# A change to a kernel

A Trainium2 kernel in raw Bass. Each change is traced through the code before it is run; then its result is given, and at the end why.

## The inputs

From the reference program:

~~~python
kernel_name = 'mk_flamingo_gated_d1_seqx_r2_3557a7'
~~~

The reference program's inputs, by name, type and shape:

~~~text
x: float32 [16, 512, 512]
ctx_1024: float32 [16, 512, 512]
g_xattn: float32 [1]
g_ffn: float32 [1]
L0_xattn_Wq: float32 [512, 1024]
L0_xattn_Wk: float32 [512, 1024]
L0_xattn_Wv: float32 [512, 1024]
L0_xattn_Wo: float32 [1024, 512]
L0_ffn_W_r: float32 [512, 512]
L0_ffn_W_k: float32 [512, 512]
L0_ffn_W_v: float32 [512, 512]
L0_ffn_mu_r: float32 [512]
L0_ffn_mu_k: float32 [512]
~~~

## The kernel

This version passes the check below. Parts that the changes do not touch are left out, as marked.

~~~python
from contextlib import ExitStack
import concourse.bass as bass
from concourse import mybir
F32 = mybir.dt.float32
F32R = mybir.dt.float32r
ALU = mybir.AluOpType
ACT = mybir.ActivationFunctionType
P = 128
HEAD = 64
WINDOW = 128
EPS = 1e-5
MASKED = -1e30
LARGEST = 3e38
HI, LO = 0, 1
PRODUCTS = ((HI, HI), (HI, LO), (LO, HI))
TILES = 4
KEYS_OF = [range(max(i - 1, 0), min(i + 2, TILES)) for i in range(TILES)]
FIRST = [sum(len(KEYS_OF[a]) for a in range(i)) for i in range(TILES)]
BLOCKS = sum(len(k) for k in KEYS_OF)
GROUPS = [(0, 4, 1), (4, 4, 2), (8, 2, 3)]
def wait_alone(eng, sem, value, passed):
    eng.wait_ge(sem, value)
    eng.sem_inc(passed, 1)
def block_of(q, k):
    return FIRST[q] + k - KEYS_OF[q][0]
PAIRS = 8
# ... lines 27 to 79 stand in the diff
        def ps(name, shape):
            return es.enter_context(nc.psum_tensor(name, shape, F32))
        def sem(name):
            return es.enter_context(nc.semaphore(name))
        w = {n: sb(f"w{n}_parts", [P, 2, DT, E], F32R) for n in "qkv"}
# ... lines 85 to 91 stand in the diff
        low_half = sb("low_half", [HEAD, TILES * P])
        out_sb = sb("out_sb", [P, 2, TILES * P])
        band = sb("band", [P, 3 * P])
        ident = sb("ident", [P, P])
        neg_max = sb("neg_max", [P, 8])
        sums = sb("sums", [P, 8])
        inv_sums = sb("inv_sums", [P, 8])
        stats = sb("stats", [P, TILES, 6])
        mean_var = sb("mean_var", [P, TILES, 2])
        var_eps = sb("var_eps", [P, TILES])
        rstd = sb("rstd", [P, TILES])
        minus_half = sb("minus_half", [P, 1])
        job_ps = [ps(f"job{i}", [P, 512]) for i in range(2)]
        score_ps = [ps(f"score{i}", [P, 512]) for i in range(2)]
        tr_ps = [ps(f"tr{i}", [P, 512]) for i in range(2)]
        out_ps = [ps(f"out{i}", [P, 512]) for i in range(2)]
        dve_passed = sem("dve_passed")
        pool_passed = sem("pool_passed")
        filled = sem("filled")
        const_done = sem("const_done")
        w_loaded = [sem(f"w_loaded{i}") for i in range(4)]
        w_hi = sem("w_hi")
        w_lo = sem("w_lo")
        in_loaded = {n: [sem(f"{n}_loaded{i}") for i in range(2)] for n in ("ctx", "x")}
        ln_step = sem("ln_step")
        rstd_ready = sem("rstd_ready")
        x_normed = sem("x_normed")
        job_full = sem("job_full")
        job_hi = sem("job_hi")
        job_done = sem("job_done")
        scored = sem("scored")
        masked = sem("masked")
        exped = sem("exped")
        inverted = sem("inverted")
        normed = sem("normed")
        tr_full = sem("tr_full")
        tr_hi = sem("tr_hi")
        tr_done = sem("tr_done")
        pv_full = sem("pv_full")
        pv_half = sem("pv_half")
        pv_done = sem("pv_done")
        stored = [sem(f"stored{i}") for i in range(2)]
        def job_value(b, job):
            if b is None:
                return HEAD_JOBS.index(job) + 1
            return len(LOOP_JOBS) * b + (len(HEAD_JOBS) + LOOP_JOBS.index(job) + 1)
        def job_bank(b, job):
            n = HEAD_JOBS.index(job) if b is None else len(HEAD_JOBS) + LOOP_JOBS.index(job)
# ... lines 140 to 147 stand in the diff
        stage = probs[:, :, :].rearrange("p h n -> p (h n)")[:, 0:4 * 512].rearrange("p (s n) -> p s n", s=4)
        block = es.enter_context(nc.Block())
        @block.sync
        def _(sp):
            def load(b, name, t):
                src = (ctx_in if name == "ctx" else x)[b, t]
                sp.dma_start(raw[name][:, t % 2, :], src).then_inc(in_loaded[name][t % 2], 16)
            def load_second(name, b_jobs, b, prefix):
                for t in (2, 3):
                    sp.wait_ge(job_full, job_value(b_jobs, prefix + (name, t - 2)))
                    load(b, name, t)
            for name, t in INPUT_JOBS[:4]:
                load(0, name, t)
            for c, (n, d, half) in enumerate(chunks):
                if c >= 4:
                    sp.wait_ge(w_lo, c - 3)
                src = {"q": wq, "k": wk, "v": wv}[n][d, :, half * 512:(half + 1) * 512]
                sp.dma_start(stage[:, c % 4, :], src).then_inc(w_loaded[c % 4], 16)
                if c == 1:
                    load_second("ctx", None, 0, ())
                if c == 3:
                    load_second("x", None, 0, ())
            for s in stored:
                sp.sem_inc(s, 16)
            def store(b, pair):
                sp.wait_ge(pv_done, pair_value(b, pair, 2, 2) + 2)
                sp.dma_start(heads_out[b, :, :, pair, :].rearrange("t p n -> p t n"),
                             out_sb[:, pair % 2, :].rearrange("p (t n) -> p t n", n=P)).then_inc(stored[pair % 2], 16)
            def batch(b, last):
                if not last:
                    for name, t in INPUT_JOBS[:4]:
                        sp.wait_ge(job_full, len(LOOP_JOBS) * b + (len(HEAD_JOBS) - len(NEXT_JOBS) + NEXT_JOBS.index(("x", 3)) + 1))
                        load(b + 1, name, t)
                for pair in range(PAIRS):
                    if pair == PAIRS - 3 and not last:
                        load_second("ctx", b, b + 1, ("next",))
                    if pair == PAIRS - 2 and not last:
                        load_second("x", b, b + 1, ("next",))
                    store(b, pair)
            with sp.Fori(0, batches - 1) as b:
                batch(b, False)
            sp.wait_ge(job_full, len(LOOP_JOBS) * (batches - 1) + len(HEAD_JOBS))
            for c in range(TILES):
                sp.dma_start(staged[:, c, :], wo[c]).then_inc(staged_loaded[c], 16)
            batch(batches - 1, True)
            for s in stored:
                sp.wait_ge(s, 16 * (1 + batches * PAIRS // 2))
        @block.tensor
        def _(pe):
            def input_job(b, job, src_b):
                name, t = job[-2:]
                value = job_value(b, job)
                bank = job_bank(b, job)
                if b is not None or HEAD_JOBS.index(job) >= 2:
                    pe.wait_ge(job_done, value - 2)
                if name == "ctx":
                    pe.wait_ge(in_loaded["ctx"][t % 2], 32 * src_b + 16 * (t // 2 + 1))
                else:
                    pe.wait_ge(x_normed, TILES * src_b + t + 1)
                for d in range(DT):
                    last = pe.transpose(bank[:, d * P:(d + 1) * P], raw[name][:, t % 2, d * P:(d + 1) * P], ident[:, :])
                last.then_inc(job_full, 1)
            def project(b, job, half=None):
                name, pair = job[-2:]
                bank = job_bank(b, job)
                if half != 1:
                    pe.wait_ge(job_done, job_value(b, job) - 2)
                src = inT["x" if name == "q" else "ctx"]
                steps = [(d, a, c) for d in range(DT) for a, c in PRODUCTS]
                n = len(steps) // 2
                for s in {None: range(2 * n), 0: range(n), 1: range(n, 2 * n)}[half]:
                    d, a, c = steps[s]
                    last = pe.matmul(bank[:, :], w[name][:, a, d, pair * P:(pair + 1) * P], src[:, c, d, :],
                                     start=s == 0, stop=s == 2 * n - 1)
                if half != 0:
                    last.then_inc(job_full, 1)
            def project_v(b, job):
                g, t = job[-2:]
                bank = job_bank(b, job)
# ... lines 227 to 234 stand in the diff
                if (b is not None) or i > 0:
                    pe.wait_ge(masked, pair_value(b, pair, 8, 2 * i))
                keys = slice(KEYS_OF[i][0] * P, (KEYS_OF[i][-1] + 1) * P)
                n = len(KEYS_OF[i]) * P
                s = pair % 2
                for a, c in PRODUCTS:
                    for h in range(2):
                        rows = slice(h * HEAD, (h + 1) * HEAD)
                        last = pe.matmul(score_ps[h][:, 0:n], qT[rows, s, a, i * P:(i + 1) * P], kT[rows, s, c, keys],
                                         start=(a, c) == (HI, HI), stop=(a, c) == (LO, HI))
                last.then_inc(scored, 1)
            def transposes(b, pair, g):
                first, n, q = GROUPS[g]
                for h in range(2):
                    m = 2 * g + h
                    pe.wait_ge(tr_done, pair_value(b, pair, 6, m + 1))
                    pe.wait_ge(normed, pair_value(b, pair, 8, 2 * q + h + 1))
                    for j in range(n):
                        last = pe.transpose(tr_ps[h][:, j * P:(j + 1) * P],
                                            probs[:, h, (first + j) * P:(first + j + 1) * P], ident[:, :])
                    last.then_inc(tr_full, 1)
            def times_v(b, pair, h):
                pe.wait_ge(pv_done, pair_value(b, pair, 2, h + 1))
# ... lines 258 to 266 stand in the diff
                    span = slice(at, at + 2 * (len(qs) - 1) + 1, 2)
                    assert [block_of(q, k) for q in qs] == [at + 2 * n for n in range(len(qs))]
                    out = out_ps[h][:, qs[0] * P:(qs[-1] + 1) * P]
                    pe.matmul(out.rearrange("p (n m) -> p n m", m=P),
                              v[:, k, head, :, :].rearrange("p a d -> p (a d)"), pT[:, h, HI, span, :],
                              start=k == 0, stop=False, skip_group_check=True)
                    last = pe.matmul(out[0:HEAD].rearrange("p (n m) -> p n m", m=P), v[:, k, head, HI, :], pT[:, h, LO, span, :],
                                     start=False, stop=k == TILES - 1, skip_group_check=True)
                last.then_inc(pv_full, 1)
            pe.wait_ge(const_done, 3)
            for job in INPUT_JOBS:
                input_job(None, job, 0)
            pe.wait_ge(job_done, job_value(None, ("x", 3)))
            pe.wait_ge(w_lo, len(chunks) // 2)
            project(None, ("q", 0))
            project(None, ("k", 0))
            project(None, ("q", 1))
            project(None, ("k", 1))
            pe.wait_ge(job_done, job_value(None, ("k", 0)))
            for t in range(TILES):
                scores(None, 0, t)
                project_v(None, v_jobs(0)[t])
            pe.wait_ge(w_lo, len(chunks))
            def batch(b, last):
                for k in range(1, PAIRS + 1):
                    for kind, what, *half in step(k, last):
                        if kind == "turn":
                            transposes(b, k - 1, what)
                        elif kind == "values":
# ... lines 296 to 302 stand in the diff
                                pe.wait_ge(job_done, job_value(b, later))
                            scores(b, k, what)
                        elif kind != "job":
                            pass
                        elif what[-2] in inT:
                            input_job(b, what, b + 1)
                        elif what[-2] in ("q", "k"):
                            if what == ("next", "q", 0):
                                pe.wait_ge(job_done, job_value(b, ("next", "x", 3)))
                            if what == ("next", "k", 0) and half[0] == 0:
# ... lines 313 to 338 stand in the diff
                    act.wait_ge(tr_full, pair_value(b, pair, 6, 2 * g + h + 1))
                    act.activation(pT[:, h, HI, first:first + n, :], tr_ps[h][:, 0:n * P].rearrange("p (n m) -> p n m", m=P),
                                   ACT.Copy).then_inc(tr_hi, 1)
            def exps(b, pair, i):
                for h in range(2):
                    c = 2 * i + h
                    act.wait_ge(masked, pair_value(b, pair, 8, c + 1))
                    act.activation(probs[:, h, score_span(i)], probs[:, h, score_span(i)], ACT.Exp,
                                   bias=neg_max[:, c:c + 1], scale=-1.0, accum_out=sums[:, c:c + 1]).then_inc(exped, 1)
            def half(b, pair, h):
                act.wait_ge(pv_full, pair_value(b, pair, 2, h + 1))
                act.wait_ge(pv_done, pair_value(b, pair, 2, h) + 2)
                act.activation(low_half[:, :], out_ps[h][HEAD:P, :], ACT.Copy).then_inc(pv_half, 1)
            half_way = len(chunks) // 2
            qk_at = {half_way + 2 + 3 * n: job for n, job in enumerate(qk_jobs(0) + qk_jobs(1))}
            for c, (n, d, hf) in enumerate(chunks):
                if c < len(INPUT_JOBS):
                    hi_part(None, HEAD_JOBS[c])
                act.wait_ge(w_loaded[c % 4], 16 * (c // 4 + 1))
                act.activation(w[n][:, HI, d, hf * 512:(hf + 1) * 512], stage[:, c % 4, :], ACT.Copy).then_inc(w_hi, 1)
                if c in qk_at:
                    hi_part(None, qk_at[c])
            for t in range(TILES):
                exps(None, 0, t)
                hi_part(None, v_jobs(0)[t])
            def batch(b, last):
                for k in range(1, PAIRS + 1):
                    units = step(k, last)
                    for n, (kind, what, *half_of) in enumerate(units):
                        if kind == "turn":
                            tr_parts(b, k - 1, what)
                        elif kind == "values":
# ... lines 371 to 392 stand in the diff
                    dve.wait_ge(tr_hi, pair_value(b, pair, 6, 2 * g + h + 1))
                    dve.tensor_tensor(pT[:, h, LO, first:first + n, :], tr_ps[h][:, 0:n * P].rearrange("p (n m) -> p n m", m=P),
                                      pT[:, h, HI, first:first + n, :].bitcast(F32), ALU.subtract).then_inc(tr_done, 1)
            def mask(b, pair, i):
                wait_alone(dve, scored, pair_value(b, pair, 4, i + 1), dve_passed)
                n = len(KEYS_OF[i]) * P
                at = (KEYS_OF[i][0] - (i - 1)) * P
                for h in range(2):
                    c = 2 * i + h
                    nc.vector.tensor_tensor_reduce(
                        out=probs[:, h, score_span(i)], in0=score_ps[h][:, 0:n], in1=band[:, at:at + n],
                        scale=-(HEAD ** -0.5), scalar=LARGEST, op0=ALU.add, op1=ALU.min,
                        accum_out=neg_max[:, c:c + 1]).then_inc(masked, 1)
            def invert(b, pair, i):
                dve.wait_ge(exped, pair_value(b, pair, 8, 2 * i + 2))
                dve.reciprocal(inv_sums[:, 2 * i:2 * i + 2], sums[:, 2 * i:2 * i + 2]).then_inc(inverted, 1)
            def add_halves(b, pair, h):
                if h == 0:
                    n = pair // 2 if b is None else PAIRS // 2 * b + pair // 2
                    dve.wait_ge(stored[pair % 2], 16 * n + 16)
                dve.wait_ge(pv_half, pair_value(b, pair, 2, h + 1))
                dve.tensor_tensor(out_sb[h * HEAD:(h + 1) * HEAD, pair % 2, :], out_ps[h][0:HEAD, :], low_half[:, :],
                                  ALU.add).then_inc(pv_done, 1)
            def ln_stats(b, t):
                base = 3 * TILES * b + 3 * t
                dve.wait_ge(in_loaded["x"][t % 2], 32 * b + 16 * (t // 2 + 1))
                dve.bn_stats(stats[:, t, :], raw["x"][:, t % 2, :]).then_inc(ln_step, 1)
                wait_alone(dve, ln_step, base + 1, dve_passed)
                dve.bn_aggr(mean_var[:, t, :], stats[:, t, :]).then_inc(ln_step, 1)
                dve.wait_ge(ln_step, base + 2)
                dve.tensor_scalar(var_eps[:, t:t + 1], mean_var[:, t, 1:2], EPS, None, ALU.add).then_inc(ln_step, 1)
            def ln_apply(b, t):
                dve.wait_ge(rstd_ready, TILES * b + t + 1)
                dve.tensor_scalar(raw["x"][:, t % 2, :], raw["x"][:, t % 2, :], mean_var[:, t, 0:1], rstd[:, t:t + 1],
                                  ALU.subtract, ALU.mult).then_inc(x_normed, 1)
            dve.wait_ge(const_done, 3)
            for s in (tr_done, pv_done):
                dve.sem_inc(s, 2)
            for t in range(2):
                ln_stats(0, t)
            for t in range(2):
                ln_apply(0, t)
            half_way = len(chunks) // 2
            qk_at = {half_way + 2 + 3 * n: job for n, job in enumerate(qk_jobs(0) + qk_jobs(1))}
            for c, (n, d, hf) in enumerate(chunks):
                if c < len(INPUT_JOBS):
                    if c == 6:
                        for t in (2, 3):
                            ln_stats(0, t)
                        for t in (2, 3):
                            ln_apply(0, t)
                    lo_part(None, HEAD_JOBS[c])
                dve.wait_ge(w_hi, c + 1)
                part = w[n][:, :, d, hf * 512:(hf + 1) * 512]
                dve.tensor_tensor(part[:, LO, :], stage[:, c % 4, :], part[:, HI, :].bitcast(F32),
                                  ALU.subtract).then_inc(w_lo, 1)
                if c in qk_at:
                    lo_part(None, qk_at[c])
            dve.wait_ge(w_lo, len(chunks))
            for t in range(TILES):
                mask(None, 0, t)
                if t > 0:
                    invert(None, 0, t - 1)
                    lo_part(None, v_jobs(0)[t - 1])
            invert(None, 0, TILES - 1)
            lo_part(None, v_jobs(0)[-1])
            def batch(b, last):
                for k in range(1, PAIRS + 1):
                    units = step(k, last)
# ... lines 462 to 469 stand in the diff
                            lo_part(b, what)
                        elif kind == "scores":
                            mask(b, k, what)
                            if what > 0:
                                invert(b, k, what - 1)
                        elif kind == "stats":
# ... lines 476 to 483 stand in the diff
        @block.gpsimd
        def _(pool):
            pool.memset(minus_half[:, :], -0.5).then_inc(filled, 1)
            pool.memset(ident[:, :], 0.0).then_inc(filled, 1)
            pool.memset(band[:, :], 0.0).then_inc(filled, 1)
            pool.wait_ge(filled, 3)
            def ln_rstd(b, t):
                pool.wait_ge(ln_step, 3 * TILES * b + 3 * (t + 1))
                pool.tensor_tensor(out=rstd[:, t:t + 1], in0=var_eps[:, t:t + 1], in1=minus_half[:, 0:1],
                                   op=ALU.pow).then_inc(rstd_ready, 1)
            def normalise(b, pair, i):
                wait_alone(pool, inverted, pair_value(b, pair, 4, i + 1), pool_passed)
                for h in range(2):
                    c = 2 * i + h
                    pool.tensor_scalar(probs[:, h, score_span(i)], probs[:, h, score_span(i)], inv_sums[:, c:c + 1], 1.0,
                                       ALU.mult, ALU.mult).then_inc(normed, 1)
            pool.affine_select(out=ident[:, :], in_=ident[:, :], compare_op=ALU.not_equal, fill=1.0, base=0,
                               pattern=[[-1, P]], channel_multiplier=1).then_inc(const_done, 1)
            pool.affine_select(out=band[:, 0:P], in_=band[:, 0:P], compare_op=ALU.is_ge, fill=MASKED,
                               base=WINDOW - P, pattern=[[1, P]], channel_multiplier=-1).then_inc(const_done, 1)
            pool.affine_select(out=band[:, 2 * P:], in_=band[:, 2 * P:], compare_op=ALU.is_ge, fill=MASKED,
                               base=WINDOW - P, pattern=[[-1, P]], channel_multiplier=1).then_inc(const_done, 1)
            for t in range(TILES):
                ln_rstd(0, t)
            for i in range(TILES):
                normalise(None, 0, i)
            def batch(b, last):
                for k in range(1, PAIRS + 1):
                    units = step(k, last)
# ... lines 513 to 524 stand in the diff
def channel_mix(nc, x, heads_in, wo, w_r, w_k, w_v, mu_r, mu_k, g_attn, g_mix, out, staged, w_loaded):
    batches = x.shape[0]
    D = x.shape[3]
    DT = D // P
    ET = wo.shape[0]
    N = TILES * P
    assert batches % 2 == 0 and batches >= 4 and DT == TILES
    with ExitStack() as es:
        def sb(name, shape, dt=F32):
            return es.enter_context(nc.sbuf_tensor(name, shape, dt))
        def ps(name, shape):
            return es.enter_context(nc.psum_tensor(name, shape, F32))
        def sem(name):
            return es.enter_context(nc.semaphore(name))
        wo_p = sb("wo_parts", [P, 2, ET, D], F32R)
        wT = {n: sb(f"w{n}T", [P, 2, DT, D], F32R) for n in "krv"}
        heads_raw = sb("heads_raw", [P, 2, ET, P])
        heads_p = sb("heads_parts", [P, 2, 2, ET, P], F32R)
        x1 = sb("x1", [P, 2, TILES, D])
        xn = sb("xn", [P, TILES, D])
        xnT = sb("xnT", [P, DT, N + 2])
        mixT = {n: sb(f"mix_{n}T", [P, 2, DT, N], F32R) for n in "kr"}
        shifted = sb("shifted", [P, 2, N])
        mixed = sb("mixed", [P, 2, N])
        relu = sb("relu", [P, 2, N])
        actT = sb("actT", [P, 2, DT, N], F32R)
        gate = staged
        mu = {n: sb(f"mu_{n}_col", [P, DT]) for n in "kr"}
        one_minus_mu = {n: sb(f"one_minus_mu_{n}", [P, DT]) for n in "kr"}
        tanh_g = sb("tanh_g", [P, 2])
        ident = sb("ident2", [P, P])
        minus_half = sb("minus_half2", [P, 1])
        stats = sb("stats2", [P, TILES, 6])
        mean_var = sb("mean_var2", [P, TILES, 2])
        var_eps = sb("var_eps2", [P, TILES])
        rstd = sb("rstd2", [P, TILES])
        proj_ps = [ps(f"proj{i}", [P, 512]) for i in range(2)]
        tr_ps = [ps(f"tr2_{i}", [P, 512]) for i in range(2)]
        mix_ps = [ps(f"mix{i}", [P, 512]) for i in range(TILES)]
        dve_passed = sem("dve_passed2")
        pool_passed = sem("pool_passed2")
        filled = sem("filled2")
        const_done = sem("const_done2")
        small_loaded = sem("small_loaded")
        small_done = sem("small_done")
        tanh_done = sem("tanh_done")
        w_turned = sem("w_turned")
        w_hi = sem("w_hi2")
        w_lo = sem("w_lo2")
        heads_loaded = [sem(f"heads_loaded{i}") for i in range(2)]
        heads_hi = sem("heads_hi")
        heads_lo = sem("heads_lo")
        x_loaded = [sem(f"x_tile_loaded{t}") for t in range(TILES)]
# ... lines 578 to 599 left out
        chunks = [("o", e) for e in range(ET)] + [(n, d) for n in "krv" for d in range(DT)]
        EARLY = 8
        MIXES = [(n, d) for n in "kr" for d in range(DT)]
        def split_chunk(c):
            n, i = chunks[c]
            if n == "o":
                return [wo_p[:, a, i, :] for a in (HI, LO)]
            return [wT[n][:, a, :, i * P:(i + 1) * P] for a in (HI, LO)]
# ... lines 608 to 619 left out
        def _(sp):
# ... lines 621 to 632 left out
            for i, g in enumerate((g_attn, g_mix)):
                sp.dma_start(tanh_g[:, i:i + 1], g.rearrange("(a n) -> a n", a=1).to_broadcast([P, 1])).then_inc(small_loaded, 16)
            for c, (n, i) in enumerate(chunks[4:], start=4):
# ... lines 636 to 665 left out
        def _(pe):
            def products(bank, left, right, count):
                n = 0
                for i in range(count):
                    for a, c in PRODUCTS:
                        last = pe.matmul(bank[:, :], left(a, i), right(c, i), start=n == 0, stop=n == 3 * count - 1)
                        n += 1
                return last
# ... lines 674 to 679 left out
            def turn(b, t):
# ... lines 681 to 683 left out
                for d in range(DT):
                    last = pe.transpose(tr_ps[t % 2][:, d * P:(d + 1) * P], xn[:, t, d * P:(d + 1) * P], ident[:, :])
                last.then_inc(tr_full, 1)
            def k_product(b, c):
# ... lines 688 to 690 left out
                products(mix_ps[c], lambda a, i: wT["k"][:, a, i, c * P:(c + 1) * P], lambda e, i: mixT["k"][:, e, i, :],
                         DT).then_inc(k_full, 1)
            def r_product(b, t):
# ... lines 694 to 696 left out
                products(mix_ps[t], lambda a, i: mixT["r"][:, a, i, t * P:(t + 1) * P], lambda e, i: wT["r"][:, e, i, :],
                         DT).then_inc(r_full, 1)
            def v_product(b, t):
# ... lines 700 to 702 left out
                products(mix_ps[t], lambda a, i: actT[:, a, i, t * P:(t + 1) * P], lambda e, i: wT["v"][:, e, i, :],
                         DT).then_inc(v_full, 1)
            def turn_chunk(c):
# ... lines 706 to 708 left out
                for d in range(DT):
                    last = pe.transpose(tr_ps[c % 2][:, d * P:(d + 1) * P], staged[:, c % 4, d * P:(d + 1) * P], ident[:, :])
                last.then_inc(w_turned, 1)
            pe.wait_ge(const_done, 1)
            pe.wait_ge(heads_lo, 2)
            for e in range(ET):
                pe.wait_ge(w_lo, e + 1)
                for t in range(2):
                    for n, (a, c) in enumerate(PRODUCTS):
                        last = pe.matmul(proj_ps[t][:, :], heads_p[:, t, a, e, :], wo_p[:, c, e, :],
                                         start=e == 0 and n == 0, stop=e == ET - 1 and n == 2)
                    if e == ET - 1:
                        last.then_inc(proj_full, 1)
# ... lines 722 to 728 left out
            for t in range(TILES):
                turn(0, t)
# ... lines 731 to 734 left out
            def batch(two, parity, has_next, has_second):
# ... lines 736 to 742 left out
                if has_next:
                    for t in range(TILES):
                        turn(b + 1, t)
# ... lines 746 to 749 left out
        def _(act):
            def heads_part(b, t):
# ... lines 752 to 754 left out
                act.activation(heads_p[:, t % 2, HI, :, :], heads_raw[:, t % 2, :, :], ACT.Copy).then_inc(heads_hi, 1)
            def turned(b, t):
                act.wait_ge(tr_full, TILES * b + (t + 1))
                act.activation(xnT[:, :, 1 + t * P:1 + (t + 1) * P], tr_ps[t % 2][:, :].rearrange("p (d n) -> p d n", n=P),
                               ACT.Copy).then_inc(tr_done, 1)
            def mix_part(b, m):
                n, d = MIXES[m]
                act.wait_ge(mix_ready, 2 * TILES * b + (m + 1))
                act.activation(mixT[n][:, HI, d, :], mixed[:, m % 2, :], ACT.Copy).then_inc(mix_hi, 1)
# ... lines 764 to 767 left out
            def act_part(b, c):
                act.wait_ge(squared, TILES * b + (c + 1))
                act.activation(actT[:, HI, c, :], relu[:, c % 2, :], ACT.Copy).then_inc(act_hi, 1)
# ... lines 771 to 773 left out
            def chunk_hi(c):
# ... lines 775 to 778 left out
                act.activation(split_chunk(c)[HI], chunk_source(c), ACT.Copy).then_inc(w_hi, 1)
# ... lines 780 to 824 left out
        def _(dve):
# ... lines 826 to 830 left out
            def statistics(b, parity, t):
                n = 3 * TILES * b
                dve.wait_ge(x1_ready, TILES * b + (t + 1))
                dve.bn_stats(stats[:, t, :], x1[:, parity, t, :]).then_inc(ln_step, 1)
                wait_alone(dve, ln_step, n + (3 * t + 1), dve_passed)
                dve.bn_aggr(mean_var[:, t, :], stats[:, t, :]).then_inc(ln_step, 1)
                dve.wait_ge(ln_step, n + (3 * t + 2))
                dve.tensor_scalar(var_eps[:, t:t + 1], mean_var[:, t, 1:2], EPS, None, ALU.add).then_inc(ln_step, 1)
            def normalise(b, parity, t):
                dve.wait_ge(rstd_ready, TILES * b + (t + 1))
                dve.tensor_scalar(xn[:, t, :], x1[:, parity, t, :], mean_var[:, t, 0:1], rstd[:, t:t + 1],
                                  ALU.subtract, ALU.mult).then_inc(xn_ready, 1)
# ... lines 843 to 849 left out
            def mix_part(b, m):
                n, d = MIXES[m]
                dve.wait_ge(mix_hi, 2 * TILES * b + (m + 1))
                dve.tensor_tensor(mixT[n][:, LO, d, :], mixed[:, m % 2, :], mixT[n][:, HI, d, :].bitcast(F32),
                                  ALU.subtract).then_inc(mix_lo, 1)
# ... lines 855 to 857 left out
            def act_part(b, c):
                dve.wait_ge(act_hi, TILES * b + (c + 1))
                dve.tensor_tensor(actT[:, LO, c, :], relu[:, c % 2, :], actT[:, HI, c, :].bitcast(F32),
                                  ALU.subtract).then_inc(act_lo, 1)
# ... lines 862 to 874 left out
            def chunk_lo(c):
                dve.wait_ge(w_hi, c + 1)
                hi, lo = split_chunk(c)
                dve.tensor_tensor(lo, chunk_source(c), hi.bitcast(F32), ALU.subtract).then_inc(w_lo, 1)
            for t in range(2):
                dve.wait_ge(heads_hi, t + 1)
                dve.tensor_tensor(heads_p[:, t, LO, :, :], heads_raw[:, t, :, :], heads_p[:, t, HI, :, :].bitcast(F32),
                                  ALU.subtract).then_inc(heads_lo, 1)
# ... lines 883 to 890 left out
            for t in range(TILES):
                normalise(0, 0, t)
# ... lines 893 to 899 left out
            def batch(two, parity, has_next, has_second):
                b = 2 * two + parity
                for t in range(TILES):
                    square(b, t)
                    if has_next and t >= 1:
                        normalise(b + 1, 1 - parity, t - 1)
# ... lines 906 to 909 left out
                if has_next:
                    normalise(b + 1, 1 - parity, TILES - 1)
# ... lines 912 to 925 left out
        def _(pool):
            def heads_part(b, t):
                pool.wait_ge(heads_hi, TILES * b + (t + 1))
                pool.tensor_tensor(out=heads_p[:, t % 2, LO, :, :], in0=heads_raw[:, t % 2, :, :],
                                   in1=heads_p[:, t % 2, HI, :, :].bitcast(F32), op=ALU.subtract).then_inc(heads_lo, 1)
# ... lines 931 to 972 left out
def build(nc, x, ctx_in, g_attn, g_mix, wq, wk, wv, wo, w_r, w_k, w_v, mu_r, mu_k, out):
    batches, S, D = x.shape
    E = wq.shape[1]
    assert S == TILES * P and E == 2 * HEAD * PAIRS
    heads = nc.dram_tensor("heads", (batches, TILES, P, PAIRS, P), F32, kind="Internal").ap()
# ... lines 978 to 981 left out
    with ExitStack() as es:
        staged = es.enter_context(nc.sbuf_tensor("staged", [P, TILES, D], F32))
        staged_loaded = [es.enter_context(nc.semaphore(f"staged_loaded{i}")) for i in range(TILES)]
        attention(nc, tiled(x), tiled(ctx_in), rows(wq), rows(wk), rows(wv), heads, staged, staged_loaded, rows(wo))
        channel_mix(nc, tiled(x), heads, rows(wo), rows(w_r), rows(w_k), rows(w_v), mu_r, mu_k, g_attn, g_mix, tiled(out),
# ... lines 987 to 989 left out
def kernel(**inputs):
# ... lines 991 to 995 left out
    for name in INPUTS:
        a = np.ascontiguousarray(inputs[name])
        arrays[f"in_{name}"] = a
        args.append(nc.dram_tensor(f"in_{name}", a.shape, mybir.dt.from_np(a.dtype), kind="ExternalInput").ap())
    out = nc.dram_tensor("out_x", arrays["in_x"].shape, F32, kind="ExternalOutput").ap()
# ... lines 1001 to 1003 left out
~~~

## The check

Each version is built for the chip and then run in the instruction-level simulator with its race detector on. The run must end, and the outputs must be finite and agree with the reference within bounds. A version can fail by a data race, a semaphore race, a deadlock, NaN or inf, wrong values, a read of memory that it has not written, or a refusal by the build. The simulator fills memory that was never written with NaN and refuses most reads of bytes that still belong to an earlier tile. The race detector takes semaphore waits and drains, with what follows from them, as order. Queue order serves between TensorE's matmuls and transposes, except in the row-tile case below; on another engine it does not order a compute instruction's write after an earlier compute instruction's read, whatever the distance. It also counts as data races, when nothing orders them, two engines on one PSUM bank and 32-partition quadrant, reads included; two matmuls from different row tiles of one tiling mode into one bank and quadrant; and two Pool instructions in which different Q7 cores both read or both write the same 16 partitions, the cores being counted from each operand's start partition. A wait on an engine's compute instruction covers its earlier compute instructions. Most reads of SBUF or PSUM bytes last written under another tensor's name are refused, padding included.

## Change 1, to the kernel above

~~~diff
--- before.py
+++ after.py
@@ -27,53 +27,53 @@
 INPUT_JOBS = [("ctx", 0), ("ctx", 1), ("x", 0), ("x", 1), ("ctx", 2), ("ctx", 3), ("x", 2), ("x", 3)]
 def qk_jobs(pair):
     return [("q", pair), ("k", pair)]
-def v_jobs(group):
-    return [("v", group, t) for t in range(TILES)]
+def v_jobs(quarter):
+    return [("v", quarter, t) for t in range(TILES)]
 HEAD_JOBS = INPUT_JOBS + qk_jobs(0) + qk_jobs(1) + v_jobs(0)
-OWN_JOBS = (qk_jobs(2) + qk_jobs(3) + qk_jobs(4) + qk_jobs(5) + v_jobs(1) + qk_jobs(6)
-            + [("k", PAIRS - 1), ("q", PAIRS - 1)])
-NEXT_JOBS = (INPUT_JOBS[:6] + [("k", 0), ("x", 2), ("x", 3), ("k", 1), ("q", 0), ("q", 1)]
-             + v_jobs(0))
-LOOP_JOBS = OWN_JOBS + [("next",) + j for j in NEXT_JOBS]
 def step(k, last):
     def nxt(*names):
         return [("job", ("next",) + name, None) for name in names]
-    if k == PAIRS and not last:
-        v0, v1, v2, v3 = nxt(*v_jobs(0))
-        return [("turn", 0), *nxt(("x", 3)), ("turn", 1), *nxt(("k", 1)), ("turn", 2), *nxt(("q", 0)), ("values", 0),
-                *nxt(("q", 1)), ("scores", 0), ("values", 1), ("scores", 1), v0, ("scores", 2), v1, ("scores", 3), v2, v3]
-    def norm(what, *tiles):
-        return [(what, t) for t in tiles] if not last else []
-    jobs = [[] for _ in range(9)]
+    def halves(*job):
+        return [[("job", job, half)] for half in range(2)]
+    turn, scores = ([[(kind, n)] for n in range(count)] for kind, count in (("turn", 3), ("scores", TILES)))
+    values = [[("values", h)] for h in range(2)]
+    (qa, qb), (ka, kb) = (halves(name, k + 1) for name in (("k", "q") if k == PAIRS - 2 else ("q", "k")))
+    va, vb = ([("job", ("v", (k + 1) // 2, 2 * ((k - 1) % 2) + n), None)] for n in range(2))
     if k < PAIRS - 1:
-        names = ("k", "q") if k == PAIRS - 2 else ("q", "k")
-        for n, name in enumerate(names):
-            for half in range(2):
-                jobs[4 * n + 2 * half].append(("job", (name, k + 1), half))
-    if k == PAIRS // 2:
-        v0, v1, v2, v3 = [[("job", job, None)] for job in v_jobs(1)]
-        jobs[8] = v0 + norm("stats", 0, 1) + v1 + v2 + norm("apply", 0, 1) + v3
-    if k == PAIRS - 2 and not last:
-        jobs[7], jobs[8] = nxt(("ctx", 0)), nxt(("ctx", 1))
-    if k == PAIRS - 1 and not last:
-        jobs[0], jobs[2], jobs[4] = nxt(("x", 0)), nxt(("x", 1), ("ctx", 2)), nxt(("ctx", 3))
-        jobs[5], jobs[6] = ([("job", ("next", "k", 0), half)] for half in range(2))
-        jobs[5] += norm("stats", 2, 3)
-        jobs[6] += norm("apply", 2, 3)
-        jobs[8] = nxt(("x", 2))
-    order = [("turn", 0), ("scores", 0), ("turn", 1), ("scores", 1), ("turn", 2), ("scores", 2), ("values", 0),
-             ("scores", 3), ("values", 1)]
-    units = []
-    for unit, behind in zip(order, jobs):
-        units += ([] if unit[0] == "scores" and k == PAIRS else [unit]) + behind
+        units = (turn[0] + qa + scores[0] + turn[1] + qb + scores[1] + turn[2] + ka + scores[2] + kb + values[0]
+                 + scores[3] + va + values[1] + vb)
+        if k == PAIRS - 4:
+            units += [("stats", 0), ("stats", 1)]
+        if k == PAIRS - 3:
+            units += [("apply", 0), ("apply", 1)]
+        if k == PAIRS - 2:
+            units = (turn[0] + qa + scores[0] + turn[1] + qb + scores[1] + turn[2] + ka + scores[2] + va + kb + values[0]
+                     + vb + scores[3] + nxt(("ctx", 0)) + values[1] + nxt(("ctx", 1)))
+    elif k == PAIRS - 1:
+        k0, k1 = halves("next", "k", 0)
+        units = (turn[0] + nxt(("x", 0)) + scores[0] + nxt(("v", 0, 0)) + turn[1] + nxt(("x", 1)) + scores[1]
+                 + nxt(("v", 0, 1)) + turn[2] + nxt(("ctx", 2)) + scores[2] + nxt(("v", 0, 2)) + nxt(("ctx", 3))
+                 + [("stats", 2), ("stats", 3)] + values[0] + k0 + scores[3] + [("apply", 2), ("apply", 3)] + k1
+                 + values[1] + nxt(("x", 2)))
+    else:
+        units = (turn[0] + nxt(("x", 3)) + turn[1] + nxt(("k", 1)) + turn[2] + nxt(("q", 0)) + values[0] + nxt(("q", 1))
+                 + scores[0] + values[1] + scores[1] + scores[2] + nxt(("v", 0, 3)) + scores[3])
+    if last:
+        units = [u for u in units if u[0] not in ("stats", "apply") and not (u[0] == "job" and u[1][0] == "next")
+                 and not (u[0] == "scores" and k == PAIRS)]
     return units
+LOOP_JOBS = [u[1] for k in range(1, PAIRS + 1) for u in step(k, False) if u[0] == "job" and u[2] != 0]
+NEXT_JOBS = [job[1:] for job in LOOP_JOBS if job[0] == "next"]
+assert len(LOOP_JOBS) % 2 == 0 and len(HEAD_JOBS) % 2 == 0
+assert all(job[0] == "next" for job in LOOP_JOBS[-len(NEXT_JOBS):])
 def attention(nc, x, ctx_in, wq, wk, wv, heads_out, staged, staged_loaded, wo):
     batches = x.shape[0]
     D = x.shape[3]
     E = wq.shape[2]
     DT = D // P
-    VH = D // HEAD
-    assert E == PAIRS * P and DT == TILES and VH == 8
+    QUARTER = E // 4
+    QH = QUARTER // HEAD
+    assert E == PAIRS * P and DT == TILES and QH == 4
     with ExitStack() as es:
         def sb(name, shape, dt=F32):
             return es.enter_context(nc.sbuf_tensor(name, shape, dt))
@@ -85,7 +85,7 @@
         inT = {n: sb(f"{n}T", [P, 2, DT, TILES * P], F32R) for n in ("ctx", "x")}
         qT = sb("qT", [P, 2, 2, TILES * P], F32R)
         kT = sb("kT", [P, 2, 2, TILES * P], F32R)
-        v = sb("v", [P, TILES, VH, 2, HEAD], F32R)
+        v = sb("v", [P, TILES, 2 * QH, 2, HEAD], F32R)
         raw = {"ctx": staged[:, 0:2, :], "x": staged[:, 2:4, :]}
         probs = sb("probs", [P, 2, BLOCKS * P])
         pT = sb("pT", [P, 2, 2, BLOCKS, P], F32R)
@@ -140,8 +140,6 @@
             return job_ps[n % 2]
         def pair_value(b, pair, per, n):
             return per * PAIRS * b + (per * pair + n) if b is not None else per * pair + n
-        def kept(k):
-            return k in (PAIRS // 2, PAIRS)
         def score_span(i):
             return slice(FIRST[i] * P, (FIRST[i] + len(KEYS_OF[i])) * P)
         chunks = [(n, d, half) for half in range(E // 512) for n in "qkv" for d in range(DT)]
@@ -227,8 +225,8 @@
                 pe.wait_ge(job_done, job_value(b, job) - 2)
                 for d in range(DT):
                     for a, c in PRODUCTS:
-                        last = pe.matmul(bank[:, :], inT["ctx"][:, a, d, t * P:(t + 1) * P],
-                                         w["v"][:, c, d, g * 512:(g + 1) * 512],
+                        last = pe.matmul(bank[:, 0:QUARTER], inT["ctx"][:, a, d, t * P:(t + 1) * P],
+                                         w["v"][:, c, d, g * QUARTER:(g + 1) * QUARTER],
                                          start=d == 0 and (a, c) == (HI, HI), stop=d == DT - 1 and (a, c) == (LO, HI))
                 last.then_inc(job_full, 1)
             def scores(b, pair, i):
@@ -258,9 +256,9 @@
                 pe.wait_ge(tr_done, pair_value(b, pair, 6, 4 + h + 1) + 2)
                 if pair == 0 and h == 0:
                     pe.wait_ge(job_done, len(LOOP_JOBS) * b + len(HEAD_JOBS))
-                if pair == PAIRS // 2 and h == 0:
-                    pe.wait_ge(job_done, job_value(b, v_jobs(1)[-1]))
-                head = (2 * pair + h) % VH
+                if pair in (2, 4, 6) and h == 0:
+                    pe.wait_ge(job_done, job_value(b, v_jobs(pair // 2)[-1]))
+                head = (2 * pair + h) % (2 * QH)
                 for k in range(TILES):
                     qs = KEYS_OF[k]
                     at = block_of(qs[0], k)
@@ -296,7 +294,7 @@
                             times_v(b, k - 1, what)
                         elif kind == "scores":
                             if what == 0 and k == 1:
-                                pe.wait_ge(job_done, len(LOOP_JOBS) * b + (len(HEAD_JOBS) - TILES))
+                                pe.wait_ge(job_done, len(LOOP_JOBS) * b + len(HEAD_JOBS))
                             elif what == 0:
                                 pre, pair = ((), k) if k < PAIRS else (("next",), 0)
                                 later = max((pre + ("q", pair), pre + ("k", pair)), key=LOOP_JOBS.index)
@@ -313,26 +311,29 @@
                                 pe.wait_ge(job_done, job_value(b, ("next", "ctx", 3)))
                             project(b, what, half[0])
                         else:
+                            if what[0] == "next":
+                                pe.wait_ge(job_done, job_value(b, ("next", "ctx", what[-1])))
                             project_v(b, what)
             with pe.Fori(0, batches - 1) as b:
                 batch(b, False)
             batch(batches - 1, True)
-        def job_parts(job):
+        def job_parts(bank, job):
             kind = [a for a in job if a != "next"]
             if kind[0] in inT:
                 t = kind[1]
                 dst = [inT[kind[0]][:, a, :, t * P:(t + 1) * P] for a in (HI, LO)]
-                return dst, "p (d n) -> p d n", {"d": DT}
+                return dst, bank[:, :].rearrange("p (d n) -> p d n", d=DT)
             if kind[0] == "v":
-                return [v[:, kind[2], :, a, :] for a in (HI, LO)], "p (h d) -> p h d", {"h": VH}
+                heads = slice(QH * (kind[1] % 2), QH * (kind[1] % 2 + 1))
+                return [v[:, kind[2], heads, a, :] for a in (HI, LO)], bank[:, 0:QUARTER].rearrange("p (h d) -> p h d", h=QH)
             dst = {"q": qT, "k": kT}[kind[0]]
-            return [dst[:, kind[1] % 2, a, :] for a in (HI, LO)], None, {}
+            return [dst[:, kind[1] % 2, a, :] for a in (HI, LO)], bank[:, :]
         @block.scalar
         def _(act):
             def hi_part(b, job):
-                dst, view, kw = job_parts(job)
+                dst, bank = job_parts(job_bank(b, job), job)
                 act.wait_ge(job_full, job_value(b, job))
-                act.activation(dst[HI], (job_bank(b, job)[:, :].rearrange(view, **kw) if kw else job_bank(b, job)[:, :]), ACT.Copy).then_inc(job_hi, 1)
+                act.activation(dst[HI], bank, ACT.Copy).then_inc(job_hi, 1)
             def tr_parts(b, pair, g):
                 first, n, _ = GROUPS[g]
                 for h in range(2):
@@ -371,22 +372,19 @@
                             half(b, k - 1, what)
                         elif kind == "job" and half_of[0] != 0:
                             hi_part(b, what)
-                        if n > 0 and units[n - 1][0] == "scores" and units[n - 1][1] < TILES - 1:
+                        if n > 0 and units[n - 1][0] == "scores":
                             exps(b, k, units[n - 1][1])
-                        if kept(k) and n > 0 and units[n - 1][:2] == ("scores", TILES - 1):
-                            exps(b, k, TILES - 1)
-                        if (kind, what) == ("turn", 0) and k > 1 and not kept(k - 1):
-                            exps(b, k - 1, TILES - 1)
+                    if units[-1][0] == "scores":
+                        exps(b, k, units[-1][1])
             with act.Fori(0, batches - 1) as b:
                 batch(b, False)
             batch(batches - 1, True)
         @block.vector
         def _(dve):
             def lo_part(b, job):
-                dst, view, kw = job_parts(job)
+                dst, bank = job_parts(job_bank(b, job), job)
                 dve.wait_ge(job_hi, job_value(b, job))
-                dve.tensor_tensor(dst[LO], (job_bank(b, job)[:, :].rearrange(view, **kw) if kw else job_bank(b, job)[:, :]), dst[HI].bitcast(F32),
-                                  ALU.subtract).then_inc(job_done, 1)
+                dve.tensor_tensor(dst[LO], bank, dst[HI].bitcast(F32), ALU.subtract).then_inc(job_done, 1)
             def tr_parts(b, pair, g):
                 first, n, _ = GROUPS[g]
                 for h in range(2):
@@ -462,8 +460,6 @@
                     for n, (kind, what, *half) in enumerate(units):
                         if kind == "turn":
                             tr_parts(b, k - 1, what)
-                            if what == 0 and k > 1 and not kept(k - 1):
-                                invert(b, k - 1, TILES - 1)
                         elif kind == "values":
                             add_halves(b, k - 1, what)
                         elif kind == "job" and half[0] != 0:
@@ -476,8 +472,10 @@
                             ln_stats(b + 1, what)
                         elif kind == "apply":
                             ln_apply(b + 1, what)
-                        if kept(k) and n > 0 and units[n - 1][:2] == ("scores", TILES - 1):
+                        if n > 0 and units[n - 1][:2] == ("scores", TILES - 1):
                             invert(b, k, TILES - 1)
+                    if units[-1][:2] == ("scores", TILES - 1):
+                        invert(b, k, TILES - 1)
             with dve.Fori(0, batches - 1) as b:
                 batch(b, False)
             batch(batches - 1, True)
@@ -513,12 +511,12 @@
                     for n, (kind, what, *_) in enumerate(units):
                         if kind == "scores" and what > 0:
                             normalise(b, k, what - 1)
-                        if kept(k) and n > 0 and units[n - 1][:2] == ("scores", TILES - 1):
+                        if n > 0 and units[n - 1][:2] == ("scores", TILES - 1):
                             normalise(b, k, TILES - 1)
-                        if (kind, what) == ("turn", 0) and k > 1 and not kept(k - 1):
-                            normalise(b, k - 1, TILES - 1)
                         if kind == "stats":
                             ln_rstd(b + 1, what)
+                    if units[-1][:2] == ("scores", TILES - 1):
+                        normalise(b, k, TILES - 1)
             with pool.Fori(0, batches - 1) as b:
                 batch(b, False)
             batch(batches - 1, True)
~~~

### Trace

1. The hunks in order.
 - `v_jobs(quarter)`, `step` rewritten, `LOOP_JOBS`/`NEXT_JOBS` derived from `step`: job order, job banks (`n % 2`), `job_full/hi/done` values.
 - `attention`: `QUARTER = E // 4` = 256, `QH` = 4, `v` is [P, 4, 8, 2, 64], the same size as before.
 - `kept` removed.
 - `project_v`: 256 columns of the bank and of `w["v"]`.
 - `times_v`: wait at pairs 2, 4, 6; `head` mod 8.
 - PE `batch`: the k == 1 wait becomes all of `len(HEAD_JOBS)`; a new wait on ctx t before a next v job.
 - `job_parts(bank, job)`: v writes four heads, chosen by quarter parity.
 - ACT, DVE, Pool: exps, invert and normalise of tile 3 move to the unit after `scores 3`, or to the step's end.

2. Job list. k=1: q2, k2, v(1,0), v(1,1). Here `(k+1)//2`=1 and `2*((k-1)%2)`=0. k=2: q3, k3, `(k+1)//2`=1, so v(1,2), v(1,3). k=3: q4, k4, v(2,0), v(2,1). k=4: q5, k5, v(2,2..3). k=5: q6, k6, v(3,0), v(3,1). k=6: names ("k","q"), so qa holds k7 and ka holds q7; va = v(3,2), vb = v(3,3), next ctx0, next ctx1. k=7: next x0, v00, x1, v01, ctx2, v02, ctx3, k0, x2. k=8: x3, k1, q0, q1, v03. For k=8, `va` and `halves` are built but unused. Counts: 4·5=20 for k=1..5, then 6, 9, 5, so 40 in LOOP_JOBS. NEXT_JOBS is 2+9+5=16. HEAD_JOBS is 8+4+4=16. The next jobs of k=6 are ctx0 and ctx1 at its end, so the last 16 are all "next" and both asserts hold. The parity of banks holds.

3. Are the lists typed consistently? `qa` is `[("job", job, half)]` with `job` the tuple from `halves(*job)`: `halves(name, k+1)` gives ("q",2), and `halves("next","k",0)` gives ("next","k",0). `nxt(("x",0))` gives ("next","x",0). `turn[0]` is a list. `turn, scores = (generator of 2)` unpacks. Inside that generator the inner comprehension uses `kind` and `count`, which is fine. The filter `u[1][0]` is evaluated only for jobs. `u[2] != 0` keeps half 1 and None. `step(k, last)` at k=7 with last drops the next jobs; scores stay for k=7.

4. Job values at step boundaries. `job_value(None, ("x",3))` = 8. `job_value(b, ("next","x",3))` and the others are in LOOP_JOBS. sp: `len(LOOP_JOBS)*b + (16-16+NEXT_JOBS.index(("x",3))+1)` is the value of x3 belonging to batch b. In the loop order batch b's ("x",3) has value 40(b-1)+16+24+index+1 = 40b+index+1. For b=0 the head order puts x3 at 8, while index of x3 in NEXT_JOBS is: ctx0, ctx1, x0, v00, x1, v01, ctx2, v02, ctx3, k0, x2, x3 → index 11, value 12. At b=0 that is head job q3-like value 12, after 8, so it is conservative. ctx3 sits before it. Loads into `raw["ctx"]` and `raw["x"]` therefore follow all transposes.

5. Do x loads overwrite x raw while ln still needs it? `load(b+1, ...)` follows x3's transpose. In k=4 `stats 0,1` wait for `in_loaded`. `apply` is at the end of k=5, and transposes x0, x1 come at k=7. Stats 2,3 for x2, x3: load_second("x", b, ..., ("next",)) waits on job_full for next x0 and x1 and is issued after `store(b, 5)`. Store of pair 5 needs pv_done of pair 5, i.e. `values` in step k=6. load_second ctx precedes store 5 (`pair == PAIRS-3` = 5) and waits for job_full of next ctx0 and ctx1, at k=6's end. ctx0 sits before `values 1` at k=6, and ctx1 after it. Those PE jobs need no store of pair 5, only the sp queue. Does anything in k=6 need store(b,5)? add_halves of pair 7 needs `stored` of pair 5: k=8. add_halves of pair 6 (k=7) needs stored of pair 4, which is issued before the load_second. load_second x at pair 6, before store(6), waits for x0, x1 at k=7 after turn 0 and turn 1: PE reaches them once x_normed is there. ctx2 at k=7 needs ctx2 loaded: issued after ctx0 full. Stats 2 on DVE waits for x2 loaded: sp waits for store(5), issued when pv_done from k=6 is up, then x0 full. No cycle.

6. ln values: `ln_rstd` on Pool at `stats` units. Pool order in k=4: after units stats, then Pool normalise of scores 3: in k=4, `scores 3` is followed by va, so `units[n-1]` is scores 3 at va and normalise comes there. Stats follow in both. k=7: stats 2,3 lie between scores 2 and scores 3. Pool normalise(7,1) at scores 2, then ln_rstd 2,3 (waits DVE ln_step), then normalise(7,2) at scores 3. DVE: mask 2, invert 1, lo parts, ln_stats 2,3, values 0 (add_halves), mask 3, invert 2. DVE does not wait on Pool until apply, when ln_rstd is done. PE `values 0` needs the turns of pair 6, v(3,3) done and pair 5's first `add_halves`. Fine. Stats' rewrite of `var_eps` columns: distinct t, previous ln_apply waited.

7. Does DVE `mean_var` or `rstd` overwrite race? rstd[t] is rewritten by Pool after ln_step, which is later than DVE's ln_apply of the prior batch on the DVE queue; a wait on the later increment covers earlier DVE instructions. For stats: bn_aggr writes mean_var after wait on ln_step by bn_stats, covering ln_apply's read.

8. v quarters. Slots: quarter parity 0 holds heads 0-3, parity 1 holds 4-7. Pair p, heads 2p, 2p+1 mod 8: pairs 0,1 → 0..3; 2,3 → 4..7; 4,5 → 0..3; 6,7 → 4..7. Columns: quarter g covers 256 columns = pairs 2g, 2g+1. Correct. Writers against readers: v(1,·) written at k=1,2 over parity 1; last read by pairs 6,7 of the previous batch, read at k=7 (pair 6) and k=8 (pair 7, values at mid step). What orders ACT's write of v(1,0) after PE's times_v? ACT waits job_full of v(1,0), a PE instruction later in program order than times_v. Covered. v(2,0) at k=3: units `scores 3, va, values 1, vb` with k=3 values of pair 2. Pairs 0,1 read parity 0 at k=1,2. Good. v(3,0) at k=5: pairs 2,3 read at k=3,4. Good. next v(0,0) at k=7: parity 0 held for pairs 4,5, read at k=5,6. Good. Reads: pair 2 at k=3 waits for v(1,3) done; pair 4 at k=5 waits for v(2,3), pair 6 at k=7 for v(3,3); pair 0 at k=1 waits 40b+16, all next v done, including v03. Complete.

9. DVE's lo write of v: its job_hi wait follows ACT, following PE. Covered.

10. inT["ctx"] overwritten too early? Next ctx0 written at k=6 after `scores 3`; own v(3,2), v(3,3), k7 must have been read: v(3,3) job precedes ctx0 in units, q7 (ka,kb) reads x. k7 is done early. PE order with job_full covers it. v(3,3)'s tile 3 is read before. inT["x"]: next x0 at k=7; q7 at k=6 earlier. Good. Next k0 at k=7 reads all ctx, waits on ctx3 done. In units: ctx3, stats, values 0, k0. The wait's `half[0]==0` holds. k1 at k=8: no own wait, but after. q0 waits on x3 done: x3 at k=8 earlier. q1 follows. Next v00 waits ctx0 done, v01 ctx1, v02 ctx2, v03 ctx3, all earlier in the queue. `w` is constant.

11. Last batch: v jobs k≤6 present; job values with b = batches-1: `40*b + 16+index+1`; own jobs come first (24), sums consistent. sp waits `40*(batches-1)+16` before the wo staging into `staged`, i.e. all input jobs transposed. Good.

12. qT/kT slot reuse. q(k+1), k(k+1) into slot (k+1)%2 at step k, while scores(k) use slot k%2. Slot (k+1)%2 was last read by scores(k-1), previous step. Next q0,k0: slot 0; k0 at k=7, between values 0 and values 1, with scores 3 of pair 7 in slot 1. Slot 0 was read by scores 6 at k=6. k1 at k=8 writes slot 1, read by scores 7 at k=7. q0, q1 at k=8: q0 slot 0, read by scores(6); q1 slot 1. Scores(next 0) wait: later of next q0 and k0, that is q0 by index. Step k=1, scores of pair 1: waits `40b+16`, all. For b=0 this includes head v jobs done; lo_part of v_jobs(0)[-1] runs before the batch. For k=1 the DVE lo of v03 is issued before its batch. Does scores(1,0) at k=1 sit after qa whose bank waits are similar? No cycle, since all jobs ≤16 were issued earlier.

13. Half-projects: qa opens an accumulation group in a bank, and other jobs may intervene only if in the other bank. In k≤5: qa … qb, no job between. k0 … k1: scores 3, apply only. k=6: units `turn2 + ka + scores2 + va + kb`. Here va = v(3,2) lies between ka and kb, the two halves of q7. LOOP index: q7 half 1 has `u[2] != 0`, so the list order is k7, v(3,2), q7, v(3,3). Which banks? index: 20 → k7, 21 → v(3,2), 22 → q7, 23 → v(3,3). n = 16+22 = 38 → bank 0 for q7; v(3,2) n = 37 → bank 1. Different, so the group is not cleared. But the wait: half 0 of q7 waits job_done ≥ value−2. value(q7)=40b+39; value−2 = 37 is k7's. k7 done came earlier. v(3,2) value 38 waits 36 done. Good. ACT/DVE follow n order: va handled before kb's half 1. Consistent with values. `jobs` order for the max in scores(7,0): `later` of q7, k7 is q7.

14. Which bytes of bank? v writes only 0:256, and ACT/DVE read 0:256. Zero-region clears bits for the whole bank by `start`; next full use begins with start. Good. But half 0 of q7 in bank 0 starts while v(3,2) in bank 1 is drained by ACT: separate banks.

15. Softmax move. Exps of tile 3 at k≤5: unit va follows `scores 3`; ACT order: at va, hi_part(va) comes, then exps(b,k,3). At k=8 no unit after scores 3, so `units[-1]` rule fires. ACT `units[-1][0]=="scores"` otherwise never. At k=8 `values 1` follows `scores 0`; `scores 1` follows → exps 0 at values 1, exps 1 at scores 2, exps 2 at v03, exps 3 at the end. Each once. k=6: scores 3, then ctx0. k=7: scores 3, then apply 2: exps there. In the last batch k=7 apply and k1 vanish: scores 3, values 1: fine. k=8 last: scores removed; units end in values 1.

16. DVE invert at k=8: invert(what−1) at scores 1, 2, 3, then invert 3 at end. Pair index k=8: `pair_value(b, 8, …)` counts on as batch b+1's pair 0. Pool matching.

17. Cross-queue deadlock? At k=7, DVE: `apply 2` before `k1` lo; invert 3 after apply 2 (`units[n-1]` is scores 3). apply needs rstd, which Pool did before normalise(7,2). Fine. Pool's normalise(7,2) waits on invert 2, issued at scores 3 on DVE before apply. ACT at k=1: exps 3 waits masked; DVE at va does lo_part(va) then invert; ACT hi_part precedes. Mask 3 is before both. PE at va waits job_done of earlier jobs. Values 0 at k: ACT half waits pv_full; DVE add_halves waits pv_half. ACT at values 0 in k≤5: exps not due. DVE before that: mask 2, invert 1 waits exped of tile 1, which ACT did at turn 2. invert(k,2) waits exps 2, done at the unit after scores 2 (kb). Good.

18. Probs overwrites: mask(k, i) writes probs' tile-i span, read by transposes of pair k−1. GROUPS: turn 0 covers blocks 0–3 (tiles 0 and part of 1), turn 1 blocks 4–7, turn 2 blocks 8–9. Tile 0 has blocks 0–1, tile 1 2–4, tile 2 5–7, tile 3 8–9. Scores 0 after turn 0, scores 1 after turn 1, scores 2 after turn 2, scores 3 last. DVE waits on `scored`, a PE increment after the transposes. At k=8 all turns come first. Transposes g wait on normed of tile q 1,2,3: turn 0 needs tile 1 normed: yes.

19. turn 2 of k+1 needs normalise(k,3), now issued in step k on Pool. Fine. Pool at k=8: normalise 3 at end. `normalise` on Pool in the head: same.

20. score bank reuse: `masked` wait 2*i per tile; scores at k=8 are adjacent (`scores 1`, `scores 2`) with each scores waiting masked of the former: DVE mask 1 is at scores 1. DVE at scores 2: mask 2, invert 1 needs exps 1, ACT at scores 2 unit. ACT exps 1 waits masked, done. v03 on PE waits job_done of q0. Fine. times_v pT: `values` overwritten by next step's turns; hidden waits `tr_done`, hi write ordered by tr_full after times_v. Good.

21. x3 at k=8: x_normed 4 from apply 3 at k=7. sp load of x3 waits next x1 full, issued at k=7 before stats 3. Store(6) follows, then pv_done at k=7. stored for pair 6 is needed only at next batch. x2 transposed after apply 2: `nxt(("x",2))` at k=7's end: yes. ctx3 load waits ctx1 full, fine. At k=7 PE x0 needs apply 0 at k=5: yes, and x0/x1 raw slots are overwritten by x2/x3 after transposing.

22. fp32r moving at N=256 is even and legal; PSUM tiles unchanged; `rearrange("p (h d) -> p h d", h=4)` on 256 gives d=64, matching `v[:, t, heads, a, :]`. The four job v head slices 0..3 or 4..7. Lines deciding the head phase's `project_v` bank and PE's `scores(…)` prologue are unchanged. HEAD_JOBS v(0,t) covers pairs 0,1 only, which matches.

23. Startup read-before-write: pair 0 reads heads 0–3 only, each written. In `lhsT` `v[:, k, head, :, :]` is 128 columns of one head. Good. First batch b=0: sp `load(1, …)` waits 12 with x3 at 8. Good.

24. Weighing: no fault follows. The riskiest new access is v(3,2) between the halves of q7; it closes by `job_bank` parity, 37 against 38. Next is the quarter overwrite of `v`, closed by ACT's `act.wait_ge(job_full, job_value(b, job))` behind PE program order. The version is forecast to pass.

Verdict before the run: it passes the check (chance of passing: 86 in 100).

### Result

The version passed the check.

## Why change 1 passed

A near version failed with a data race:

~~~text
RaceCondition: Single-core race (core 0)
READ(ctxT) without proper synchronization with prior op WRITE(ctxT) which is Activation instruction #185, but this READ is only synchronized with Activation instructions through #180.
Prior Instruction I-3522 : ACT Activation wait:S[job_full]>=R[Activation_tmp_3519] out=[dt.float32r@ctxT_set+256:[[4096, 128], [512, 4], [1, 128]]] in=[dt.float32@job0_set:[[512, 128], [1, 512]], 0, 1, 0] func=ActivationFunctionType.Copy  update:S[job_hi]++1
[cut]
~~~

From that version to this one:

~~~diff
--- before.py
+++ after.py
@@ -49,5 +49,5 @@
         if k == PAIRS - 2:
             units = (turn[0] + qa + scores[0] + turn[1] + qb + scores[1] + turn[2] + ka + scores[2] + va + kb + values[0]
-                     + nxt(("ctx", 0)) + scores[3] + vb + values[1] + nxt(("ctx", 1)))
+                     + vb + scores[3] + nxt(("ctx", 0)) + values[1] + nxt(("ctx", 1)))
     elif k == PAIRS - 1:
         k0, k1 = halves("next", "k", 0)
@@ -66,4 +66,5 @@
 NEXT_JOBS = [job[1:] for job in LOOP_JOBS if job[0] == "next"]
 assert len(LOOP_JOBS) % 2 == 0 and len(HEAD_JOBS) % 2 == 0
+assert all(job[0] == "next" for job in LOOP_JOBS[-len(NEXT_JOBS):])
 def attention(nc, x, ctx_in, wq, wk, wv, heads_out, staged, staged_loaded, wo):
     batches = x.shape[0]
@@ -311,4 +312,6 @@
                             project(b, what, half[0])
                         else:
+                            if what[0] == "next":
+                                pe.wait_ge(job_done, job_value(b, ("next", "ctx", what[-1])))
                             project_v(b, what)
             with pe.Fori(0, batches - 1) as b:
~~~

The easiest place to break is step `PAIRS - 1`. There `nxt(("v", 0, 2))` comes one job after `nxt(("ctx", 2))`, with only `scores[2]` between them.

`project_v` itself waits only for `job_done` at `job_value(b, job) - 2`. The value of ctx 2 is 40b+47 and that of v(0,2) is 40b+48, so this wait reaches 40b+46, which is v(0,1). It frees the bank but does not show that `inT["ctx"]` tile 2 is written. `pe.wait_ge(job_done, job_value(b, ("next", "ctx", what[-1])))` raises the wait to 40b+47. DVE's lo part waits `job_hi`, so ACT's write is covered too.

The near version lacks that line. Its message names an ACT write at `ctxT_set+256`, which is tile 2, HI, from `job0_set`. Ctx 2 has n = 46, bank 0, which fits. The message cuts off the reader, but its numbers fit v(0,2) on PE. From the hi part of v(0,1) ACT issues two exps of tile 1, the two copies of turn 2 and then the hi part of ctx 2, five instructions on, as #185 is from #180.

The other move in the diff mends a different fault. In the near version own v(3,3) stood behind next ctx 0, which the last batch drops, so its job value there is one more than the jobs counted; the new assert refuses such an order.

For the other tiles the bank wait or an earlier wait suffices. v(0,0) and v(0,1) sit at least two jobs behind their ctx tiles, and v(0,3) follows `k0`'s wait for ctx 3.

The rule comes from the message and the check: a cross-engine read needs a wait that covers the write. The Trainium skill (The Big Picture) likewise says that engines synchronise only through semaphores.

On a chip. No chip run of this version is shown, and a pass in the simulator leaves that open.

The trace in hindsight. The forecast was right. Step 10 decided it: "v02 ctx2" states the added wait. It did not notice that the bank wait falls one job short there, and step 24 ranked v(3,2) and the `v` overwrite as riskier instead.

Step 4 is false in "head job q3-like value 12": HEAD_JOBS has eight input jobs, then q0, k0, q1, k1, so value 12 is ("k", 1). The wait stays conservative.

The result settles, for the simulator, the doubts on job order, quarter reuse of `v` and the moved tile 3 softmax. Steps 13 and 15 to 17 recount correctly. Step 14 has half 0 of q7 start while v(3,2) is drained, but `ka` precedes `va` in the queue; it is half 1 that can run then, and the banks still differ. Step 23 is false in "pair 0 reads heads 0–3 only": pair 0 reads heads 0 and 1, and pairs 0 and 1 together read 0 to 3, all written by the printed head jobs.

To carry over. When jobs are reordered in a two-bank pipeline, check each consumer that follows its producer by one job: the value-minus-2 wait that frees the bank does not cover the producer's result, so the data needs its own wait.
